# A change to a kernel

A Trainium2 kernel in raw Bass. Each change is traced through the code before it is run; then its result is given, and at the end why.

## The inputs

The reference program's inputs, by name, type and shape:

~~~text
L0_attn_x: float32 [16, 512, 128]
L0_attn_W_kv: float32 [128, 32]
L0_attn_g_kv: float32 [32]
L0_attn_W_kdec: float32 [32, 128]
L0_attn_W_vdec: float32 [32, 128]
L0_attn_W_q: float32 [128, 64]
L0_attn_W_qdec: float32 [64, 128]
L0_attn_W_krope: float32 [128, 512]
L0_attn_W_qrope: float32 [64, 512]
L0_attn_W_o: float32 [128, 128]
L0_ffn_router_w: float32 [16, 128]
L0_ffn_correction_bias: float32 [16]
L0_ffn_gate_w: float32 [16, 128, 32]
L0_ffn_up_w: float32 [16, 128, 32]
L0_ffn_down_w: float32 [16, 32, 128]
L0_ffn_shared_gate_w: float32 [256, 128]
L0_ffn_shared_up_w: float32 [256, 128]
L0_ffn_shared_down_w: float32 [128, 256]
~~~

## The kernel

This version passes the check below. Parts that the changes do not touch are left out, as marked.

~~~python
import concourse.bass as bass
from concourse import mybir
from contextlib import ExitStack
B, T, C = 16, 512, 128
NH, HD, RD = 16, 8, 32
FD = HD + RD
QR, KR = 64, 32
E, NG, HE = 16, 4, 32
EG = E // NG
TOPG, TOPK = 2, 4
HS = 256
P = 128
NT = T // P
RMS_EPS, LN_EPS = 1e-6, 1e-5
BH = P // FD
FR = BH * FD
SLOTS = (2 * NH + BH - 1) // BH * BH
FB = SLOTS // BH
HG = 4
GROUPS = NH // HG
PAIRS = NH // 2
SCALE = 1.0 / float(FD) ** 0.5
HIDDEN = -1e30
SLOT = 32
VW = HD + 1
PS = 5
MAX_STEPS = (((0, 3, 0),), ((0, 2, 0), (0, 0, 384)), ((1, 3, 0),), ((1, 2, 0), (1, 0, 384)),
             ((0, 1, 0), (1, 1, 256)))
EXP_STEPS = (((0, 0, 0),), ((0, 1, 0), (0, 3, 384)), ((1, 0, 0),), ((1, 1, 0), (1, 3, 384)),
             ((0, 2, 0), (1, 2, 256)))
SB = PS * PAIRS
HALVES = 2
CHUNKS = 6
AHEAD = 13
def steady_steps():
    at = [[] for _ in range(SB)]
    def put(step, *item):
        at[step].append(item)
    put(0, "load_x", 1, 0, 0)
    put(0, "load_residual", -1, 0, 0)
    for n in range(CHUNKS):
        put(n // 2, "stack", 0, 1, n)
        put(22 + n, "stack", 1, 0, n)
    put(1, "turn_x", 1, 0, 0)
    put(2, "latents", 1, 0, 0)
    put(5, "values", 0, 0, 0)
    for t, (k, q, c, f) in enumerate(((3, 4, 5, (7, 8, 9)), (6, 8, 9, (12, 13, 14)),
                                      (10, 11, 14, (16, 17, 18)), (15, 16, 17, (19, 20, 21)))):
        put(k, "k_rope", 1, t, 0)
        put(q, "q_rope", 1, t, 0)
        put(c, "contents", 1, t, 0)
        for n in range(3):
            put(f[n], "features", 1, t, n)
    for g in range(GROUPS):
        put((10 * g + 13) % SB, "pv", 0 if 10 * g + 13 < SB else -1, g, 0)
        put((10 * g + 15) % SB, "turn", 0 if 10 * g + 15 < SB else -1, g, 0)
        put((10 * g - 3) % SB, "rows", 0 if g else 1, g, 0)
    put(6, "turn_heads", -1, 0, 0)
    put(7, "project_out", -1, 0, 0)
    put(9, "x1", -1, 0, 0)
    put(11, "turn_x1", -1, 0, 0)
    put(12, "logits", -1, 0, 0)
    for n in range(7):
        put(21 + 2 * n, "route", -1, n, 0)
    steps = []
    for n in range(SB):
        m = n + AHEAD
        steps.append(("max", m // SB, m % SB // PS, m % PS))
        steps += at[n]
        steps.append(("exp", 0, n // PS, n % PS))
    return steps
STEADY = steady_steps()
ITEMS = {phase: [item for item in STEADY if item[1] in batches] for phase, batches in
         (("before", (1,)), ("first", (0, 1)), ("steady", (-1, 0, 1)), ("last", (-1, 0)), ("after", (-1,)))}
SCRATCH = ("turn_x", "latents", "k_rope", "q_rope", "contents", "features", "turn_heads",
           "project_out", "turn_x1", "logits")
SCRATCH_BANKS = (2, 3)
def scratch_uses(b, phase):
    def uses(p):
        return [item for item in ITEMS[p] if item[0] in SCRATCH]
    n0, n1, n2, n3 = (len(uses(p)) // 2 for p in ("before", "first", "steady", "last"))
    start = {"before": 0, "first": n0, "steady": n2 * (b - 1) + (n0 + n1), "last": n0 + n1 + n2 * (B - 2),
             "after": n0 + n1 + n2 * (B - 2) + n3}[phase]
    return {item: (n % 2, start + (n // 2 + 1)) for n, item in enumerate(uses(phase))}
def slots_of(n, i, half):
    heads = [h for h in range(NH * half // HALVES, NH * (half + 1) // HALVES) if (n * NH + h) % BH == i]
    return heads[0], heads[-1] + 1, (n * NH + heads[0]) // BH, (n * NH + heads[-1]) // BH + 1
STACKED = 16 * CHUNKS * BH
FE = E * HE
FH = FE + HS
HB = FH // P
ROUTED = FE // P
def chunk_items():
    items = []
    for n, block in enumerate([*range(ROUTED, HB), *range(ROUTED)]):
        items.append(("hidden", n, block))
        if n >= HB - NT:
            items.append(("down", n - (HB - NT), 0))
        if n == 3:
            items.append(("split", 0, 0))
    items += [("weights", 0, 0), ("norm", 0, 0)]
    return items
CHUNK_ITEMS = chunk_items()
def count_of(c):
    return c // 2 + 1
def after(engine, semaphore, value):
    if not isinstance(value, int) or value > 0:
        engine.wait_ge(semaphore, value)
def mla_moe_kernel(nc, x, w_qkv, w_kvdec, g_kv, w_qdec, w_krope, w_qrope, w_o, router, bias,
                   gate, up, down, sgate, sup, sdown, cos, sin, out, x1_dram, x1t_dram, cw_dram):
    f32, f32r, bf16 = mybir.dt.float32, mybir.dt.float32r, mybir.dt.bfloat16
    ALU, ACT, AX = mybir.AluOpType, mybir.ActivationFunctionType, mybir.AxisListType
    ctx = ExitStack()
    def sb(name, shape, dt=f32):
        return ctx.enter_context(nc.sbuf_tensor(name, shape, dt))
    def sem(name):
        return ctx.enter_context(nc.semaphore(name))
    with ctx:
# ... lines 119 to 133 left out
        lower = sb("lower", [P, E, E])
# ... lines 135 to 150 left out
        va = sb("va", [P, NT, NH * VW + SLOT - VW])
        probs = sb("probs", [P, 2, 2 * PS, T])
        nm = sb("nm", [P, 2, NT, HG])
        rows = sb("rows", [HG, 1, 2, T], f32r)
        ot = sb("ot", [P, T])
# ... lines 156 to 168 left out
        gmask = sb("gmask", [P, NT, NG])
        masked = sb("masked", [P, NT, E])
        above = sb("above", [P, E, E])
        equal = sb("equal", [P, E, E])
        rank = sb("rank", [P, NT, E])
# ... lines 174 to 176 left out
        psum = ctx.enter_context(nc.psum_tensor("psum", [P, 8, T], f32))
# ... lines 178 to 180 left out
        CONSTS = 9
# ... lines 182 to 194 left out
        s_mxr = sem("maxima_taken")
        s_nmt = sem("maxima_transposed")
        s_mh = sem("max_hi_ready")
        s_ml = sem("max_lo_ready")
        s_row = [sem(f"max_rows_placed{g}") for g in range(GROUPS)]
        s_st = sem("scores_made")
        s_exp = sem("exponentials_ready")
        s_msk = sem("future_zeroed")
        s_pv = sem("values_weighted")
        s_oc = sem("weighted_copied")
        s_otr = sem("weighted_transposed")
        s_rs = sem("inverse_sums_ready")
        s_on = sem("heads_normalised")
        s_var = sem("variance_ready")
        s_rstd = sem("rstd_ready")
        s_x1 = sem("x1_ready")
        s_cw = sem("expert_weights_ready")
        s_kept = sem("x1_stored")
        s_keptt = sem("x1t_stored")
        s_keptw = sem("expert_weights_stored")
        s_dve = sem("dve_chain")
        arena = probs[:, :, :, :].rearrange("p a s t -> p (a s t)")
        taken = [0]
        def view(size):
            taken[0] += size
            return arena[:, taken[0] - size:taken[0]]
# ... lines 221 to 261 left out
        def _(sp):
            for dst, src in ((wqkv[:, :], w_qkv), (wkvd[QR:QR + KR, 0:2 * P], w_kvdec), (gkv[QR:QR + KR, :], g_kv),
# ... lines 264 to 267 left out
                             (sin_sb[:, :, :], sin.rearrange("(n p) d -> p n d", p=P))):
                sp.dma_start(dst, src).then_inc(s_w, 16)
            def attend(b, phase):
                use = scratch_uses(b, phase)
                for item in ITEMS[phase]:
                    kind, d, u, k = item
                    c = b + d
                    if kind == "load_x":
                        after(sp, s_qct, c)
                        sp.dma_start(xn[:, :, :], x[c].rearrange("(n p) d -> p n d", p=P)).then_inc(s_x, 16)
                    elif kind == "load_residual":
                        after(sp, s_x1, NT * c)
                        sp.dma_start(xr[:, :, :], x[c].rearrange("(n p) d -> p n d", p=P)).then_inc(s_xr, 16)
                    elif kind == "stack":
                        if k == 0:
                            if u == 0:
                                n, made = use[("features", 1, NT - 1, 2)]
                                after(sp, s_read[n], made)
                            after(sp, s_exp, SB * c - (SB // 2 if u == 0 else 0))
                        n, part = k // 3, k % 3
                        stack, source = ((ks, (hi, lo, hi)), (qs, (hi, hi, lo)))[n]
                        for i in range(BH):
                            h0, h1, f0, f1 = slots_of(n, i, u)
                            sp.dma_start(stack[part * FD:part * FD + FD, h0:h1:BH, :].bitcast(f32),
                                         source[part][i * FD:i * FD + FD, f0:f1, :].bitcast(f32)).then_inc(s_stk[u], 16)
                    elif kind == "rows":
                        after(sp, s_mh, GROUPS * c + u + 1)
                        after(sp, s_ml, GROUPS * c + u + 1)
                        for n in range(2):
                            sp.dma_start(qs[3 * FD + n:3 * FD + n + 1, HG * u:HG * u + HG, :].bitcast(f32),
                                         rows[:, 0, n, :].bitcast(f32)).then_inc(s_row[u], 16)
                    elif kind == "turn_x1":
                        after(sp, s_x1, NT * c + NT)
                        sp.dma_start(x1_dram[c].rearrange("(n p) d -> p n d", p=P), x1[:, :, :]).then_inc(s_kept, 16)
                    elif kind == "logits":
                        n, made = use[("turn_x1", -1, 0, 0)]
                        after(sp, s_read[n], made)
                        sp.dma_start(x1t_dram[c], x1t[:, :]).then_inc(s_keptt, 16)
                    elif kind == "route" and u == 6:
                        after(sp, s_cw, c + 1)
                        sp.dma_start(cw_dram[c], cw[:, :, :].rearrange("p n e -> p (n e)")).then_inc(s_keptw, 16)
# ... lines 309 to 317 left out
            sp.wait_ge(s_keptw, 16 * B)
            sp.wait_ge(s_pv, GROUPS * B)
            for dst, src in ((w_in[:, 0, :], gate), (w_in[:, 1, :], up), (w_in[:, 2, 0:HS], sgate), (w_in[:, 2, HS:], sup),
                             (wdn[:, 0:FE].rearrange("p (k c) -> p k c", c=C), down.rearrange("(k p) c -> p k c", p=P)),
                             (wdn[:, FE:].rearrange("p (k c) -> p k c", c=C), sdown.rearrange("(k p) c -> p k c", p=P))):
                sp.dma_start(dst, src).then_inc(s_we, 16)
            def chunk(c, q):
                if not isinstance(c, int) or c + 1 < B:
                    after(sp, s_u, HB * c)
                    after(sp, s_ct, c)
                    sp.dma_start(xdt[1 - q], x1t_dram[c + 1]).then_inc(s_dxt[1 - q], 16)
                    sp.dma_start(cwd[1 - q].rearrange("p n e -> p (n e)"), cw_dram[c + 1]).then_inc(s_dxt[1 - q], 16)
                    after(sp, s_zd, c)
                    sp.dma_start(xd[1 - q], x1_dram[c + 1].rearrange("(n p) d -> p n d", p=P)).then_inc(s_dx[1 - q], 16)
                if not isinstance(c, int) or c >= 1:
                    after(sp, s_od, NT * c)
                    sp.dma_start(out[c - 1].rearrange("(n p) d -> p n d", p=P), yd[1 - q]).then_inc(s_out[1 - q], 16)
# ... lines 335 to 348 left out
        def _(pool):
            pool.memset(ident[:, :], 0.0).then_inc(s_zero, 1)
            pool.memset(identb[:, :], 0.0).then_inc(s_zero, 1)
            pool.memset(maskb[:, :], 0.0).then_inc(s_zero, 1)
            pool.memset(lower[:, :, :], 0.0).then_inc(s_zero, 1)
            pool.memset(feat[:, :, 2 * NH:, :], 0.0).then_inc(s_zero, 1)
            pool.memset(ones[:, :], 1.0).then_inc(s_const, 1)
# ... lines 356 to 364 left out
            def attend(b, phase):
                use = scratch_uses(b, phase)
                for item in ITEMS[phase]:
                    kind, d, u, k = item
                    c = b + d
                    if kind == "contents":
                        if u == 0:
                            after(pool, s_va, c)
                        after(pool, s_ms, NT * c + u + 1)
                        pool.tensor_tensor(out=rr[:, u:u + 1], in0=ms[:, u:u + 1], in1=mhalf[:, 0:1],
                                           op=ALU.pow).then_inc(s_rr, 1)
                    elif kind in ("k_rope", "q_rope"):
                        n = kind == "q_rope"
                        bank, made = use[item]
                        after(pool, s_read[bank], made)
                        rope = feat[:, u % 2, NH * n:NH * n + NH, HD:]
                        pool.tensor_tensor(out=rope, in0=rope, in1=turned[n][:, :, :], op=ALU.add).then_inc(s_rope, 1)
                    elif kind == "values":
                        after(pool, s_pv, GROUPS * c)
                        after(pool, s_vn, NT * c + NT)
                        pool.tensor_tensor(out=va[:, :, 0:NH * VW].rearrange("p n (h d) -> p n h d", h=NH)[:, :, :, 0:HD],
                                           in0=vn[:, :, :, :], in1=rr[:, :].unsqueeze(2).unsqueeze(3).to_broadcast([P, NT, NH, HD]),
                                           op=ALU.mult).then_inc(s_va, 1)
                    elif kind == "exp" and k == PS - 1:
                        after(pool, s_msk, 3 * (PAIRS * c + u))
                        after(pool, s_exp, PS * (PAIRS * c + u) + PS)
                        pool.tensor_tensor(out=tick[:, 1:2], in0=mhalf[:, 0:1], in1=mhalf[:, 0:1], op=ALU.add)
                        at = probs[:, (u // 2) % 2, :, :]
                        s = PS * (u % 2)
                        for part in (at[:, s:s + 4, 0:P], at[:, s + 1:s + 4:2, 3 * P:4 * P],
                                     at[:, s + 4, :].rearrange("p (a c) -> p a c", a=2)[:, :, 0:P]):
                            pool.affine_select(out=part, in_=part, compare_op=ALU.is_ge, fill=0.0, base=0,
                                               pattern=[[0, part.shape[1]], [1, P]],
                                               channel_multiplier=-1).then_inc(s_msk, 1)
                    elif kind == "x1":
                        after(pool, s_var, c + 1)
                        pool.tensor_tensor(out=rstd[:, :], in0=ve[:, :], in1=mhalf[:, :], op=ALU.pow).then_inc(s_rstd, 1)
            attend(-1, "before")
            attend(0, "first")
            attend(1, "steady")
            with pool.Fori(2, B - 1) as b:
                attend(b, "steady")
            attend(B - 1, "last")
            attend(B, "after")
# ... lines 409 to 416 left out
            def chunk(c, q):
                if not isinstance(c, int) or c >= 1:
                    after(pool, s_vd, c)
                    pool.tensor_tensor(out=rstd[:, :], in0=ve[:, :], in1=mhalf[:, :], op=ALU.pow).then_inc(s_rd, 1)
# ... lines 421 to 432 left out
        def _(act):
            act.wait_ge(s_const, CONSTS)
            def attend(b, phase):
                use = scratch_uses(b, phase)
                for item in ITEMS[phase]:
                    kind, d, u, k = item
                    c = b + d
                    if item in use:
                        n, made = use[item]
                        bank = psum[:, SCRATCH_BANKS[n], :]
                    if kind == "turn_x":
                        after(act, s_made[n], made)
                        act.activation(xt[:, :], bank, ACT.Copy).then_inc(s_read[n], 1)
                    elif kind == "latents":
                        after(act, s_made[n], made)
                        act.activation(qct[:, :], bank[0:QR + KR, :], ACT.Copy).then_inc(s_qct, 1)
                        act.activation(sq[:, :], bank[0:QR + KR, :], ACT.Square).then_inc(s_read[n], 1)
                    elif kind == "contents":
                        after(act, s_va, c)
                        after(act, s_rr, NT * c + u + 1)
                        parts = bank[:, 0:3 * P].rearrange("p (n h d) -> p n h d", n=3, h=NH)
                        act.activation(vn[:, u, :, :], parts[:, 2, :, :], ACT.Copy).then_inc(s_vn, 1)
                        act.activation(feat[:, u % 2, NH:2 * NH, 0:HD], parts[:, 0, :, :], ACT.Copy)
                        act.activation(feat[:, u % 2, 0:NH, 0:HD], parts[:, 1, :, :], ACT.Copy,
                                       scale=rr[:, u:u + 1]).then_inc(s_read[n], 1)
                    elif kind == "features":
                        if u == 0 and k == 0:
                            for half in range(HALVES):
                                after(act, s_stk[half], STACKED * c)
                        after(act, s_made[n], made)
                        f0, f1 = 4 * k, min(4 * k + 4, FB)
                        act.activation(hi[0:FR, f0:f1, u * P:u * P + P],
                                       bank[0:FR, 0:(f1 - f0) * P].rearrange("p (f t) -> p f t", t=P),
                                       ACT.Copy).then_inc(s_hi, 1)
                    elif kind == "exp":
                        m = PS * u + k
                        if m % (2 * PS) == 0:
                            after(act, s_pv, GROUPS * c + u // 2 - 1)
                        after(act, s_st, SB * c + m + 1)
                        act.activation(probs[:, (u // 2) % 2, PS * (u % 2) + k, :], psum[:, 4 + m % 2, :], ACT.Exp,
                                       scale=SCALE).then_inc(s_exp, 1)
                    elif kind == "rows":
                        after(act, s_row[(u - 1) % GROUPS], 32 * c + 32 if u else 32 * c)
                        after(act, s_nmt, GROUPS * c + u + 1)
                        act.activation(rows[:, 0, 0, :], psum[0:HG, 7, :], ACT.Copy).then_inc(s_mh, 1)
                    elif kind == "pv":
                        after(act, s_otr, GROUPS * c + u)
                        after(act, s_pv, GROUPS * c + u + 1)
                        act.activation(ot[:, :], psum[:, 6, :], ACT.Copy).then_inc(s_oc, 1)
                    elif kind == "turn_heads":
                        after(act, s_keptt, 16 * c)
                        after(act, s_made[n], made)
                        act.activation(ont[:, :], bank, ACT.Copy).then_inc(s_read[n], 1)
                    elif kind == "turn_x1":
                        after(act, s_made[n], made)
                        act.activation(x1t[:, :], bank, ACT.Copy).then_inc(s_read[n], 1)
                    elif kind == "logits":
                        after(act, s_cw, c)
                        after(act, s_made[n], made)
                        act.activation(sc[:, :, :], bank[:, 0:NT * E].rearrange("p (n e) -> p n e", n=NT), ACT.Exp,
                                       scale=-1.0).then_inc(s_read[n], 1)
# ... lines 494 to 500 left out
            act.wait_ge(s_we, 16 * 6)
            act.activation(w_hi, w_in, ACT.Copy).then_inc(s_wh, 1)
            act.wait_ge(s_pick, 3)
            act.activation(picks_r, picks, ACT.Copy).then_inc(s_wh, 1)
            def chunk(c, q):
                for kind, n, block in CHUNK_ITEMS:
                    if kind == "split" and (not isinstance(c, int) or c + 1 < B):
                        after(act, s_dxt[1 - q], 32 * count_of(c + 1))
                        after(act, s_u, HB * c)
                        act.activation(x_hi[1 - q], xdt[1 - q], ACT.Copy).then_inc(s_xh, 1)
                    elif kind == "weights" and (not isinstance(c, int) or c + 1 < B):
                        after(act, s_ct, c + 2)
                        act.activation(cw_hi[1 - q], psum[0:E, 4, :], ACT.Copy).then_inc(s_ch, 1)
                    elif kind == "hidden" and (not isinstance(c, int) or 0 <= c < B):
                        after(act, s_hu, HB * c + n - 1)
                        after(act, s_g, HB * c + n + 1)
                        act.activation(act_out[n % 2], psum[:, n % 2, :], ACT.Silu).then_inc(s_act, 1)
            chunk(-1, 1)
            chunk(0, 0)
# ... lines 520 to 526 left out
            chunk(B - 1, 1)
            chunk(B, 0)
        @block.vector
        def _(dve):
            dve.memset(ks[96:P, :, :].bitcast(f32), 1.0).then_inc(s_const, 1)
            dve.memset(va[:, :, :], 1.0).then_inc(s_const, 1)
            dve.wait_ge(s_w, 16 * 11)
            dve.tensor_scalar(wkvg[QR:QR + KR, :], wkvd[QR:QR + KR, 0:2 * P], gkv[QR:QR + KR, 0:1], None,
                              ALU.mult).then_inc(s_const, 1)
            LINKS = 37
            def attend(b, phase):
                use = scratch_uses(b, phase)
                linked = [0]
                def link(ins):
                    linked[0] += 1
                    ins.then_inc(s_dve, 1)
                    after(dve, s_dve, LINKS * (b - 1) + linked[0])
                def ranks(out_, mine, other, gt, eq, low):
                    dve.tensor_tensor(gt, other, mine, ALU.is_gt)
                    link(dve.tensor_tensor(eq, other, mine, ALU.is_equal))
                    link(dve.tensor_tensor(eq, eq, low, ALU.mult))
                    link(dve.tensor_tensor(gt, gt, eq, ALU.add))
                    link(dve.tensor_reduce(out_, gt, AX.X, ALU.add))
                for item in ITEMS[phase]:
                    kind, d, u, k = item
                    c = b + d
                    if item in use:
                        n, made = use[item]
                        bank = psum[:, SCRATCH_BANKS[n], :]
                    if kind in ("k_rope", "q_rope"):
                        which = kind == "q_rope"
                        after(dve, s_rope, 2 * (NT * c + u - 1) + which + 1)
                        after(dve, s_made[n], made)
                        src = bank.rearrange("p (h d) -> p h d", h=NH)
                        H = RD // 2
# ... lines 562 to 567 left out
                    elif kind == "contents":
                        after(dve, s_made[n], made)
                        dve.tensor_scalar(ms[:, u:u + 1], bank[:, 3 * P:3 * P + 1], 1.0 / KR, RMS_EPS,
                                          ALU.mult, ALU.add).then_inc(s_ms, 1)
                    elif kind == "features":
                        after(dve, s_hi, 3 * (NT * c + u) + k + 1)
# ... lines 574 to 576 left out
                                          hi[0:FR, f0:f1, u * P:u * P + P].bitcast(f32), ALU.subtract).then_inc(s_read[n], 1)
                    elif kind == "max":
                        m = PS * u + k
                        g = u // 2
                        if m % (2 * PS) == 0:
                            after(dve, s_nmt, GROUPS * c + g - 1)
                        after(dve, s_mx, SB * c + m + 1)
                        if k == PS - 1:
                            a = dve.tensor_reduce(nm[:, g % 2, 1, 2 * (u % 2):2 * (u % 2) + 2],
                                                  psum[:, m % 2, :].rearrange("p (a c) -> p a c", a=2), AX.X, ALU.max, negate=True)
                        else:
                            for i, qt, c0 in MAX_STEPS[k]:
                                h = 2 * (u % 2) + i
                                a = dve.tensor_reduce(nm[:, g % 2, qt, h:h + 1], psum[:, m % 2, c0:c0 + (qt + 1) * P],
                                                      AX.X, ALU.max, negate=True)
                        a.then_inc(s_mxr, 1)
                    elif kind == "rows":
                        after(dve, s_mh, GROUPS * c + u + 1)
                        dve.tensor_tensor(rows[:, 0, 1, :], psum[0:HG, 7, :], rows[:, 0, 0, :].bitcast(f32),
                                          ALU.subtract).then_inc(s_ml, 1)
                    elif kind == "turn":
                        after(dve, s_otr, GROUPS * c + u + 1)
                        heads = psum[:, 7, :].rearrange("p (n h c) -> p n h c", n=NT, h=HG)
                        dve.reciprocal(rs[:, :, :].unsqueeze(3), heads[:, :, :, HD:HD + 1]).then_inc(s_rs, 1)
                        after(dve, s_rs, GROUPS * c + u + 1)
                        dve.tensor_tensor(on[:, :, HG * u:HG * u + HG, :], heads[:, :, :, 0:HD],
                                          rs[:, :, :].unsqueeze(3).to_broadcast([P, NT, HG, HD]),
                                          ALU.mult).then_inc(s_on, 1)
                    elif kind == "project_out":
                        after(dve, s_xr, 16 * c + 16)
                        after(dve, s_made[n], made)
                        dve.tensor_tensor(z[:, :, :], bank.rearrange("p (n d) -> p n d", n=NT), xr[:, :, :],
                                          ALU.add).then_inc(s_read[n], 1)
                        after(dve, s_read[n], made)
                        for t in range(NT):
# ... lines 612 to 616 left out
                        link(a)
                        dve.tensor_scalar(ve[:, :].unsqueeze(2), mv[:, :, 1:2], LN_EPS, None, ALU.add).then_inc(s_var, 1)
                    elif kind == "x1":
                        after(dve, s_rstd, c + 1)
                        after(dve, s_kept, 16 * c)
                        for t in range(NT):
                            dve.tensor_scalar(x1[:, t, :], z[:, t, :], mv[:, t, 0:1], rstd[:, t:t + 1], ALU.subtract,
                                              ALU.mult).then_inc(s_x1, 1)
                    elif kind == "route" and u == 0:
                        n, made = use[("logits", -1, 0, 0)]
# ... lines 627 to 635 left out
                        dve.tensor_tensor(s1, a0, a1, ALU.min)
                        dve.tensor_tensor(s2, a2, a3, ALU.max)
                        link(dve.tensor_tensor(s3, a2, a3, ALU.min))
                        dve.tensor_tensor(s4, s0, s2, ALU.min)
                        link(dve.tensor_tensor(s5, s1, s3, ALU.max))
                        link(dve.tensor_tensor(s1, s0, s2, ALU.max))
                        link(dve.tensor_tensor(s3, s4, s5, ALU.max))
                        link(dve.tensor_tensor(s0, s1, s3, ALU.add))
                    elif kind == "route" and u == 1:
                        gs = t2[:, 0, :].rearrange("p (n g) -> p n g", n=NT)
                        NG2 = [P, NT, NG, NG]
                        gt, eq = (v[:, 0:NG, :].rearrange("p n (g f) -> p n g f", g=NG) for v in (above, equal))
                        ranks(gmask[:, :, :], gs.unsqueeze(3).to_broadcast(NG2), gs.unsqueeze(2).to_broadcast(NG2),
                              gt, eq, lower[:, 0:NG, 0:NG].unsqueeze(1).to_broadcast(NG2))
                        link(dve.tensor_scalar(gmask[:, :, :], gmask[:, :, :], TOPG - 0.5, -3e38, ALU.is_gt, ALU.mult))
                        link(dve.tensor_tensor(masked[:, :, :].rearrange("p n (g e) -> p (n g) e", g=NG),
                                               sbias[:, :, :].rearrange("p n (g e) -> p (n g) e", g=NG),
                                               gmask[:, :, :].rearrange("p n g -> p (n g)").unsqueeze(2).to_broadcast([P, NT * NG, EG]),
                                               ALU.add))
                    elif kind == "route" and u < 6:
                        v = masked[:, u - 2, :]
                        ranks(rank[:, u - 2, :], v.unsqueeze(2).to_broadcast([P, E, E]), v.unsqueeze(1).to_broadcast([P, E, E]),
                              above[:, :, :], equal[:, :, :], lower[:, :, :])
                    elif kind == "route":
                        link(dve.tensor_scalar(rank[:, :, :], rank[:, :, :], TOPK - 0.5, None, ALU.is_lt))
                        link(dve.tensor_tensor(rank[:, :, :], rank[:, :, :], sc[:, :, :], ALU.mult))
                        link(dve.tensor_reduce(wsum[:, 0, :], rank[:, :, :], AX.X, ALU.add))
                        link(dve.tensor_scalar(wsum[:, 0, :], wsum[:, 0, :], 1e-20, None, ALU.add))
                        link(dve.reciprocal(wsum[:, 1, :], wsum[:, 0, :]))
                        after(dve, s_keptw, 16 * c)
                        dve.tensor_tensor(cw[:, :, :], rank[:, :, :], wsum[:, 1, :].unsqueeze(2).to_broadcast([P, NT, E]),
                                          ALU.mult).then_inc(s_cw, 1)
                assert linked[0] in (0, LINKS)
            attend(-1, "before")
            attend(0, "first")
# ... lines 671 to 677 left out
            DLINKS = 2
            def chunk(c, q):
                def link(ins, n):
                    ins.then_inc(s_dvd, 1)
                    after(dve, s_dvd, DLINKS * (c - 1) + n)
                for kind, n, block in CHUNK_ITEMS:
# ... lines 684 to 690 left out
                    elif kind == "hidden" and (not isinstance(c, int) or 0 <= c < B):
                        after(dve, s_act, HB * c + n + 1)
                        after(dve, s_u, HB * c + n + 1)
                        h = hid[q][block]
                        dve.tensor_tensor(h, psum[:, 2 + n % 2, :], act_out[n % 2], ALU.mult).then_inc(s_hu, 1)
                        if block < ROUTED:
                            after(dve, s_hu, HB * c + n + 1)
                            after(dve, s_cb, ROUTED * c + block + 1)
                            dve.tensor_tensor(h, psum[:, 4 + block % 2, :], h, ALU.mult).then_inc(s_hid, 1)
                    elif kind == "norm" and (not isinstance(c, int) or c >= 1):
                        after(dve, s_dx[1 - q], 16 * count_of(c - 1))
                        after(dve, s_dn, NT * c)
                        dve.tensor_tensor(zd[1 - q], psum[:, 6 + 1 - q, :].rearrange("p (n d) -> p n d", n=NT), xd[1 - q],
                                          ALU.add).then_inc(s_zd, 1)
                        after(dve, s_zd, c)
                        for t in range(NT):
# ... lines 707 to 711 left out
                        link(a, 2)
                        dve.tensor_scalar(ve[:, :].unsqueeze(2), mv[:, :, 1:2], LN_EPS, None, ALU.add).then_inc(s_vd, 1)
                        after(dve, s_out[1 - q], 16 * (count_of(c - 1) - 1))
                        after(dve, s_rd, c)
                        for t in range(NT):
                            dve.tensor_scalar(yd[1 - q][:, t, :], zd[1 - q][:, t, :], mv[:, t, 0:1], rstd[:, t:t + 1],
                                              ALU.subtract, ALU.mult).then_inc(s_od, 1)
            chunk(-1, 1)
            chunk(0, 0)
# ... lines 721 to 730 left out
        def _(pe):
            pe.wait_ge(s_w, 16 * 11)
            pe.wait_ge(s_const, CONSTS)
            def attend(b, phase):
                use = scratch_uses(b, phase)
                def wait_use(item):
                    after(pe, s_read[use[item][0]], use[item][1])
                for item in ITEMS[phase]:
# ... lines 739 to 750 left out
                    elif kind == "latents":
                        wait_use(("turn_x", d, 0, 0))
                        pe.matmul(bank[0:QR + KR, :], wqkv[:, :], xt[:, :], start=True, stop=True).then_inc(s_made[n], 1)
                    elif kind == "k_rope":
                        pe.matmul(bank, xt[:, at], wkr[:, :], start=True, stop=True).then_inc(s_made[n], 1)
                    elif kind == "q_rope":
                        if u == 0:
                            wait_use(("latents", d, 0, 0))
                        pe.matmul(bank, qct[0:QR, at], wqr[:, :], start=True, stop=True).then_inc(s_made[n], 1)
                    elif kind == "contents":
                        pe.matmul(bank[:, 0:P], qct[0:QR, at], wqd[:, :], start=True, stop=True)
                        pe.matmul(bank[:, P:3 * P], qct[QR:QR + KR, at], wkvg[QR:QR + KR, :], start=True, stop=True)
                        pe.matmul(bank[:, 3 * P:3 * P + 1], sq[QR:QR + KR, at], ones[QR:QR + KR, :],
                                  start=True, stop=True).then_inc(s_made[n], 1)
                    elif kind == "features":
                        if k == 0:
# ... lines 767 to 769 left out
                        for f in range(4 * k, min(4 * k + 4, FB)):
                            a = pe.transpose(bank[0:FR, (f - 4 * k) * P:(f - 4 * k) * P + P],
                                             tile[:, f * FR:f * FR + FR], ident[:, :])
                        a.then_inc(s_made[n], 1)
                    elif kind == "max":
                        m = PS * u + k
                        if m % (SB // HALVES) == 0:
                            half = m // (SB // HALVES)
                            after(pe, s_stk[half], STACKED * c + STACKED)
                        after(pe, s_mxr, SB * c + m - 1)
                        for i, qt, c0 in MAX_STEPS[k]:
                            w = (qt + 1) * P
                            dst = psum[:, m % 2, c0:c0 + w]
                            pe.matmul(dst, qs[0:3 * FD, 2 * u + i, qt * P:qt * P + P],
                                      ks[0:3 * FD, 2 * u + i, 0:w], start=True, stop=False)
                            a = pe.matmul(dst[:, w - P:w], identb[:, :], maskb[:, :], start=False, stop=True)
                        a.then_inc(s_mx, 1)
                    elif kind == "rows":
                        after(pe, s_mxr, SB * c + 2 * PS * (u + 1))
                        after(pe, s_ml, GROUPS * c + u)
                        after(pe, s_on, GROUPS * c + u - 1)
                        for qt in range(NT):
                            a = pe.matmul(psum[0:HG, 7, qt * P:qt * P + P], nm[:, u % 2, qt, :], ident[:, :],
                                          start=True, stop=True)
                        a.then_inc(s_nmt, 1)
                    elif kind == "exp":
                        m = PS * u + k
                        if m % (2 * PS) == 0:
                            after(pe, s_row[u // 2], 32 * c + 32)
                        after(pe, s_exp, SB * c + m - 1)
                        for i, kt, c0 in EXP_STEPS[k]:
                            h = 2 * u + i
                            w = T - kt * P
                            a = pe.matmul(psum[:, 4 + m % 2, c0:c0 + w], ks[0:3 * FD + 2, h, kt * P:kt * P + P],
                                          qs[0:3 * FD + 2, h, kt * P:T], start=True, stop=True)
                        a.then_inc(s_st, 1)
                    elif kind == "pv":
                        if u == 0:
                            after(pe, s_va, c + 1)
                        after(pe, s_msk, 6 * (GROUPS * c + u) + 6)
                        after(pe, s_oc, GROUPS * c + u)
                        for kt in range(NT):
                            for j in range(HG):
                                i, s = j % 2, PS * (j // 2)
                                slot, c0 = ((s + 4, 2 * P * i) if kt == 2 else
                                            (s + 2 * i + (kt > 0), 3 * P if kt == 3 else 0))
                                w = T - kt * P
                                h = HG * u + j
                                a = pe.matmul(psum[SLOT * j:SLOT * j + SLOT, 6, kt * P:T], va[:, kt, h * VW:h * VW + SLOT],
                                              probs[:, u % 2, slot, c0:c0 + w], start=kt == 0, stop=kt == NT - 1)
                        a.then_inc(s_pv, 1)
                    elif kind == "turn":
                        after(pe, s_oc, GROUPS * c + u + 1)
                        after(pe, s_ml, GROUPS * c + u + 2 if phase != "after" else GROUPS * B)
                        after(pe, s_on, GROUPS * c + u)
                        for qt in range(NT):
                            a = pe.transpose(psum[:, 7, qt * P:qt * P + P], ot[:, qt * P:qt * P + P], ident[:, :])
                        a.then_inc(s_otr, 1)
                    elif kind == "turn_heads":
                        after(pe, s_on, GROUPS * c + GROUPS)
                        for t in range(NT):
                            a = pe.transpose(bank[:, t * P:t * P + P], on[:, t, :, :].rearrange("p h d -> p (h d)"), ident[:, :])
                        a.then_inc(s_made[n], 1)
                    elif kind == "project_out":
                        wait_use(("turn_heads", d, 0, 0))
                        for t in range(NT):
                            a = pe.matmul(bank[:, t * P:t * P + P], ont[:, t * P:t * P + P], wo[:, :], start=True, stop=True)
                        a.then_inc(s_made[n], 1)
                    elif kind == "turn_x1":
# ... lines 839 to 842 left out
                    elif kind == "logits":
                        wait_use(("turn_x1", d, 0, 0))
                        for t in range(NT):
                            a = pe.matmul(bank[:, t * E:t * E + E], x1t[:, t * P:t * P + P], rw[:, :], start=True, stop=True)
# ... lines 847 to 853 left out
            attend(B, "after")
            pe.wait_ge(s_mxr, SB * B)
            pe.wait_ge(s_exp, SB * B)
            pe.wait_ge(s_on, GROUPS * B)
            pe.wait_ge(s_cw, B)
            pe.wait_ge(s_we, 16 * 6)
            pe.wait_ge(s_wl, 1)
            pe.wait_ge(s_wh, 2)
            def split_product(dst, cols, q):
                which, at = cols // T, slice(cols % T, cols % T + P)
                pe.matmul(dst, w_hi[:, which, at], x_hi[q], start=True, stop=False)
                pe.matmul(dst, w_hi[:, which, at], x_lo[q], start=False, stop=False)
                return pe.matmul(dst, w_lo[:, which, at], x_hi[q], start=False, stop=True)
            def chunk(c, q):
                for kind, n, block in CHUNK_ITEMS:
# ... lines 869 to 874 left out
                    elif kind == "hidden" and (not isinstance(c, int) or 0 <= c < B):
# ... lines 876 to 879 left out
                        after(pe, s_act, HB * c + n - 1)
                        split_product(psum[:, n % 2, :], at, q).then_inc(s_g, 1)
                        after(pe, s_hu, HB * c + n - 1)
                        split_product(psum[:, 2 + n % 2, :], at + step, q).then_inc(s_u, 1)
                        if block < ROUTED:
                            if block == 0:
# ... lines 886 to 889 left out
                            pe.matmul(dst, picks_r[:, cols], cw_hi[q], start=True, stop=False)
                            pe.matmul(dst, picks_r[:, cols], cw_lo[q], start=False, stop=True).then_inc(s_cb, 1)
                    elif kind == "down" and (not isinstance(c, int) or c >= 1):
                        if n == 0:
# ... lines 894 to 911 left out
def kernel(**inputs):
# ... lines 913 to 945 left out
    for name, v in arrays.items():
        sent["in_" + name] = _np.ascontiguousarray(v)
        args.append(nc.dram_tensor("in_" + name, v.shape, f32, kind="ExternalInput").ap())
    args.append(nc.dram_tensor("out_0", (B, T, C), f32, kind="ExternalOutput").ap())
    args.append(nc.dram_tensor("x1_kept", (B, T, C), f32, kind="Internal").ap())
    args.append(nc.dram_tensor("x1t_kept", (B, C, T), f32, kind="Internal").ap())
    args.append(nc.dram_tensor("weights_kept", (B, P, NT * E), f32, kind="Internal").ap())
# ... lines 953 to 956 left out
~~~

## The check

Each version is built for the chip and then run in the instruction-level simulator with its race detector on. The run must end, and the outputs must be finite and agree with the reference within bounds. A version can fail by a data race, a semaphore race, a deadlock, NaN or inf, wrong values, a read of memory that it has not written, or a refusal by the build. The simulator fills memory that was never written with NaN and refuses most reads of bytes that still belong to an earlier tile.

## Change 1, to the kernel above

~~~diff
--- before.py
+++ after.py
@@ -40,12 +40,12 @@
     put(0, "load_residual", -1, 0, 0)
     for n in range(CHUNKS):
         put(n // 2, "stack", 0, 1, n)
-        put(22 + n, "stack", 1, 0, n)
+        put(20 + n // 2, "stack", 1, 0, n)
     put(1, "turn_x", 1, 0, 0)
     put(2, "latents", 1, 0, 0)
     put(5, "values", 0, 0, 0)
-    for t, (k, q, c, f) in enumerate(((3, 4, 5, (7, 8, 9)), (6, 8, 9, (12, 13, 14)),
-                                      (10, 11, 14, (16, 17, 18)), (15, 16, 17, (19, 20, 21)))):
+    for t, (k, q, c, f) in enumerate(((3, 4, 4, (8, 9, 9)), (5, 6, 7, (11, 12, 13)),
+                                      (10, 11, 12, (14, 15, 16)), (13, 14, 15, (17, 18, 19)))):
         put(k, "k_rope", 1, t, 0)
         put(q, "q_rope", 1, t, 0)
         put(c, "contents", 1, t, 0)
@@ -58,10 +58,10 @@
     put(6, "turn_heads", -1, 0, 0)
     put(7, "project_out", -1, 0, 0)
     put(9, "x1", -1, 0, 0)
-    put(11, "turn_x1", -1, 0, 0)
-    put(12, "logits", -1, 0, 0)
+    put(20, "turn_x1", -1, 0, 0)
+    put(21, "logits", -1, 0, 0)
     for n in range(7):
-        put(21 + 2 * n, "route", -1, n, 0)
+        put(24 + 2 * n, "route", -1, n, 0)
     steps = []
     for n in range(SB):
         m = n + AHEAD
@@ -82,6 +82,8 @@
     start = {"before": 0, "first": n0, "steady": n2 * (b - 1) + (n0 + n1), "last": n0 + n1 + n2 * (B - 2),
              "after": n0 + n1 + n2 * (B - 2) + n3}[phase]
     return {item: (n % 2, start + (n // 2 + 1)) for n, item in enumerate(uses(phase))}
+MAX_BANKS = (0, 1, 6)
+MAX_FREE = {m % 3: m + 1 - SB for m in range(SB - 3, SB)}
 def slots_of(n, i, half):
     heads = [h for h in range(NH * half // HALVES, NH * (half + 1) // HALVES) if (n * NH + h) % BH == i]
     return heads[0], heads[-1] + 1, (n * NH + heads[0]) // BH, (n * NH + heads[-1]) // BH + 1
@@ -208,6 +210,10 @@
         s_var = sem("variance_ready")
         s_rstd = sem("rstd_ready")
         s_x1 = sem("x1_ready")
+        s_pool = sem("pool_chain")
+        s_above = sem("rank_terms_ready")
+        s_rank = sem("ranks_ready")
+        s_compared = sem("experts_compared")
         s_cw = sem("expert_weights_ready")
         s_kept = sem("x1_stored")
         s_keptt = sem("x1t_stored")
@@ -396,6 +402,14 @@
                             pool.affine_select(out=part, in_=part, compare_op=ALU.is_ge, fill=0.0, base=0,
                                                pattern=[[0, part.shape[1]], [1, P]],
                                                channel_multiplier=-1).then_inc(s_msk, 1)
+                    elif kind == "route" and 2 <= u < 6:
+                        n = NT * c + u - 2
+                        after(pool, s_compared, n + 1)
+                        pool.tensor_tensor(out=equal[:, :, :], in0=equal[:, :, :], in1=lower[:, :, :],
+                                           op=ALU.mult).then_inc(s_pool, 1)
+                        after(pool, s_pool, n + 1)
+                        pool.tensor_tensor(out=above[:, :, :], in0=above[:, :, :], in1=equal[:, :, :],
+                                           op=ALU.add).then_inc(s_above, 1)
                     elif kind == "x1":
                         after(pool, s_var, c + 1)
                         pool.tensor_tensor(out=rstd[:, :], in0=ve[:, :], in1=mhalf[:, :], op=ALU.pow).then_inc(s_rstd, 1)
@@ -478,7 +492,7 @@
                     elif kind == "pv":
                         after(act, s_otr, GROUPS * c + u)
                         after(act, s_pv, GROUPS * c + u + 1)
-                        act.activation(ot[:, :], psum[:, 6, :], ACT.Copy).then_inc(s_oc, 1)
+                        act.activation(ot[:, :], psum[:, 7, :], ACT.Copy).then_inc(s_oc, 1)
                     elif kind == "turn_heads":
                         after(act, s_keptt, 16 * c)
                         after(act, s_made[n], made)
@@ -533,7 +547,7 @@
             dve.wait_ge(s_w, 16 * 11)
             dve.tensor_scalar(wkvg[QR:QR + KR, :], wkvd[QR:QR + KR, 0:2 * P], gkv[QR:QR + KR, 0:1], None,
                               ALU.mult).then_inc(s_const, 1)
-            LINKS = 37
+            LINKS = 21
             def attend(b, phase):
                 use = scratch_uses(b, phase)
                 linked = [0]
@@ -541,12 +555,6 @@
                     linked[0] += 1
                     ins.then_inc(s_dve, 1)
                     after(dve, s_dve, LINKS * (b - 1) + linked[0])
-                def ranks(out_, mine, other, gt, eq, low):
-                    dve.tensor_tensor(gt, other, mine, ALU.is_gt)
-                    link(dve.tensor_tensor(eq, other, mine, ALU.is_equal))
-                    link(dve.tensor_tensor(eq, eq, low, ALU.mult))
-                    link(dve.tensor_tensor(gt, gt, eq, ALU.add))
-                    link(dve.tensor_reduce(out_, gt, AX.X, ALU.add))
                 for item in ITEMS[phase]:
                     kind, d, u, k = item
                     c = b + d
@@ -583,11 +591,11 @@
                         after(dve, s_mx, SB * c + m + 1)
                         if k == PS - 1:
                             a = dve.tensor_reduce(nm[:, g % 2, 1, 2 * (u % 2):2 * (u % 2) + 2],
-                                                  psum[:, m % 2, :].rearrange("p (a c) -> p a c", a=2), AX.X, ALU.max, negate=True)
+                                                  psum[:, MAX_BANKS[m % 3], :].rearrange("p (a c) -> p a c", a=2), AX.X, ALU.max, negate=True)
                         else:
                             for i, qt, c0 in MAX_STEPS[k]:
                                 h = 2 * (u % 2) + i
-                                a = dve.tensor_reduce(nm[:, g % 2, qt, h:h + 1], psum[:, m % 2, c0:c0 + (qt + 1) * P],
+                                a = dve.tensor_reduce(nm[:, g % 2, qt, h:h + 1], psum[:, MAX_BANKS[m % 3], c0:c0 + (qt + 1) * P],
                                                       AX.X, ALU.max, negate=True)
                         a.then_inc(s_mxr, 1)
                     elif kind == "rows":
@@ -645,18 +653,32 @@
                         gs = t2[:, 0, :].rearrange("p (n g) -> p n g", n=NT)
                         NG2 = [P, NT, NG, NG]
                         gt, eq = (v[:, 0:NG, :].rearrange("p n (g f) -> p n g f", g=NG) for v in (above, equal))
-                        ranks(gmask[:, :, :], gs.unsqueeze(3).to_broadcast(NG2), gs.unsqueeze(2).to_broadcast(NG2),
-                              gt, eq, lower[:, 0:NG, 0:NG].unsqueeze(1).to_broadcast(NG2))
+                        mine, other = gs.unsqueeze(3).to_broadcast(NG2), gs.unsqueeze(2).to_broadcast(NG2)
+                        after(dve, s_rank, NT * c)
+                        dve.tensor_tensor(gt, other, mine, ALU.is_gt)
+                        link(dve.tensor_tensor(eq, other, mine, ALU.is_equal))
+                        link(dve.tensor_tensor(eq, eq, lower[:, 0:NG, 0:NG].unsqueeze(1).to_broadcast(NG2), ALU.mult))
+                        link(dve.tensor_tensor(gt, gt, eq, ALU.add))
+                        link(dve.tensor_reduce(gmask[:, :, :], gt, AX.X, ALU.add))
                         link(dve.tensor_scalar(gmask[:, :, :], gmask[:, :, :], TOPG - 0.5, -3e38, ALU.is_gt, ALU.mult))
                         link(dve.tensor_tensor(masked[:, :, :].rearrange("p n (g e) -> p (n g) e", g=NG),
                                                sbias[:, :, :].rearrange("p n (g e) -> p (n g) e", g=NG),
                                                gmask[:, :, :].rearrange("p n g -> p (n g)").unsqueeze(2).to_broadcast([P, NT * NG, EG]),
                                                ALU.add))
-                    elif kind == "route" and u < 6:
-                        v = masked[:, u - 2, :]
-                        ranks(rank[:, u - 2, :], v.unsqueeze(2).to_broadcast([P, E, E]), v.unsqueeze(1).to_broadcast([P, E, E]),
-                              above[:, :, :], equal[:, :, :], lower[:, :, :])
                     elif kind == "route":
+                        if u >= 3:
+                            n = NT * c + u - 3
+                            after(dve, s_above, n + 1)
+                            dve.tensor_reduce(rank[:, u - 3, :], above[:, :, :], AX.X, ALU.add).then_inc(s_rank, 1)
+                        if u < 6:
+                            n = NT * c + u - 2
+                            v = masked[:, u - 2, :]
+                            mine, other = v.unsqueeze(2).to_broadcast([P, E, E]), v.unsqueeze(1).to_broadcast([P, E, E])
+                            after(dve, s_rank, n)
+                            dve.tensor_tensor(above[:, :, :], other, mine, ALU.is_gt)
+                            dve.tensor_tensor(equal[:, :, :], other, mine, ALU.is_equal).then_inc(s_compared, 1)
+                    if kind == "route" and u == 6:
+                        after(dve, s_rank, NT * c + NT)
                         link(dve.tensor_scalar(rank[:, :, :], rank[:, :, :], TOPK - 0.5, None, ALU.is_lt))
                         link(dve.tensor_tensor(rank[:, :, :], rank[:, :, :], sc[:, :, :], ALU.mult))
                         link(dve.tensor_reduce(wsum[:, 0, :], rank[:, :, :], AX.X, ALU.add))
@@ -776,10 +798,10 @@
                         if m % (SB // HALVES) == 0:
                             half = m // (SB // HALVES)
                             after(pe, s_stk[half], STACKED * c + STACKED)
-                        after(pe, s_mxr, SB * c + m - 1)
+                        after(pe, s_mxr, SB * c + (m - 2 if m >= 3 else MAX_FREE[m]))
                         for i, qt, c0 in MAX_STEPS[k]:
                             w = (qt + 1) * P
-                            dst = psum[:, m % 2, c0:c0 + w]
+                            dst = psum[:, MAX_BANKS[m % 3], c0:c0 + w]
                             pe.matmul(dst, qs[0:3 * FD, 2 * u + i, qt * P:qt * P + P],
                                       ks[0:3 * FD, 2 * u + i, 0:w], start=True, stop=False)
                             a = pe.matmul(dst[:, w - P:w], identb[:, :], maskb[:, :], start=False, stop=True)
@@ -807,7 +829,8 @@
                         if u == 0:
                             after(pe, s_va, c + 1)
                         after(pe, s_msk, 6 * (GROUPS * c + u) + 6)
-                        after(pe, s_oc, GROUPS * c + u)
+                        after(pe, s_ml, GROUPS * c + u + 2 if phase != "after" else GROUPS * B)
+                        after(pe, s_on, GROUPS * c + u)
                         for kt in range(NT):
                             for j in range(HG):
                                 i, s = j % 2, PS * (j // 2)
@@ -815,13 +838,11 @@
                                             (s + 2 * i + (kt > 0), 3 * P if kt == 3 else 0))
                                 w = T - kt * P
                                 h = HG * u + j
-                                a = pe.matmul(psum[SLOT * j:SLOT * j + SLOT, 6, kt * P:T], va[:, kt, h * VW:h * VW + SLOT],
+                                a = pe.matmul(psum[SLOT * j:SLOT * j + SLOT, 7, kt * P:T], va[:, kt, h * VW:h * VW + SLOT],
                                               probs[:, u % 2, slot, c0:c0 + w], start=kt == 0, stop=kt == NT - 1)
                         a.then_inc(s_pv, 1)
                     elif kind == "turn":
                         after(pe, s_oc, GROUPS * c + u + 1)
-                        after(pe, s_ml, GROUPS * c + u + 2 if phase != "after" else GROUPS * B)
-                        after(pe, s_on, GROUPS * c + u)
                         for qt in range(NT):
                             a = pe.transpose(psum[:, 7, qt * P:qt * P + P], ot[:, qt * P:qt * P + P], ident[:, :])
                         a.then_inc(s_otr, 1)
~~~

### Trace

1. Hunks in order.
- Schedule: next-batch half-0 `stack` moves from steps 22..27 to 20..22. The (k, q, c, f) tuples change; contents for t=0 moves from 5 to 4 and its features to 8, 9, 9.
- `turn_x1`/`logits` move to 20/21 and `route` to 24..36. The unchanged `put(5, "values", 0, 0, 0)` stands between these edits.
- `MAX_BANKS`, `MAX_FREE`: three PSUM banks 0, 1, 6 for max.
- New semaphores `s_pool`, `s_above`, `s_rank`, `s_compared`.
- Pool gains two `tensor_tensor` per route u=2..5 on `equal`, `above`, `lower`.
- ACT `pv` copies bank 7 instead of 6.
- DVE: LINKS 37 to 21, max reads by `MAX_BANKS`, route split between engines.
- PE: max waits and banks, `pv` into bank 7, and the `s_ml`/`s_on` waits moved from `turn` to `pv`.

2. Stack. For d=1, u=0 at step 20, c=b+1, SP waits for the last features read (step 19) and `s_exp` at 40(b+1)-20 = 40b+20, meaning exps m=0..19 of batch b are complete. Those are the last readers of heads 0..7, and their max reads came earlier through the rows. Max m=0 of the next batch is at step 27 and waits `s_stk[0]`. In "before", c=0 gives a negative value and no wait on `s_exp`, with no earlier exps to protect. This is sound.

3. `feat` reuse. Could t=3 overwrite `feat[1]` while t=1 is still being transposed? `k_rope` t=3 is at step 13, and so is features (1,2). The t loop inserts t=1's features before t=3's k_rope. On DVE, features waits `s_hi`, which follows ACT's wait on `s_made`, so the transposes are complete. Contents t=3 on ACT is at 15, after its own features copy at 13. For t=2, k_rope at 10 follows features t=0 at 9. Order holds.

4. Contents against values, since contents t=0 crossed step 5. Pool lines: `if u == 0: after(pool, s_va, c)` under contents, and under values the only increment, `.then_inc(s_va, 1)`, once per batch.
- attend(-1, "before"): only d=1 items, so contents has c=0. `after` with 0 issues no wait. Values (d=0) is absent. `s_va` = 0 at the end.
- attend(0, "first"): items with d 0 and 1. At step 4 the list holds q_rope t=0, then contents t=0 with d=1, so c=1: Pool waits `s_va` >= 1. Values for batch 0 is in step 5, later in the same Pool stream.

5. Question: can anything else raise `s_va` to 1? The printed code increments it only in Pool's values. Pool has one instruction stream, and a wait there holds everything behind it; the Trainium skill's architecture page gives each engine one stream with its own program counter. The values instruction that would satisfy the wait is therefore never reached. Before the change, both items were in step 5 and `put(5, "values", ...)` ran before the t loop, so values came first and the wait was already met.

6. Spread of the stop. ACT's contents also does `after(act, s_va, c)` with c=1 at step 4, so ACT stalls too. Pool's exp mask for n=4 comes after the step's items, so `s_msk` stays 0. PE's `pv` g=0 at step 13 needs `s_msk` >= 6. No engine can advance past this. Values itself would need only `s_pv` >= 0 and `s_vn` >= 4, which attend(-1) supplies; only its queue position is wrong. In a middle batch, b=5, the wait would be `s_va` >= 6 before values 5 makes it 6, the same cycle.

7. Max banks. The range 37..39 gives `MAX_FREE` = {1: -2, 2: -1, 0: 0}. For m=0 the previous user of bank 0 is m=39, so 40c; m=1 follows m=37, 40c-2; m=2 follows 38, 40c-1. For m=3, `m - 2` = 1 means m=0 is reduced. Bank 6 no longer has another attend user in printed lines. All counts agree.

8. Bank 7 shared by rows, pv and turn. `pv` u waits `s_ml` at 4c+u+2, so rows u+1 is consumed, and `s_on` at 4c+u, so turn u-1 is consumed. Turn waits `s_oc` at 4c+u+1, so ACT's copy is done. Rows u+2 at step 10u+17 comes after turn at 10u+15 and waits `s_on` at 4c+u+1. For u=3, rows 0 of the next batch is at step 37, before pv at step 3. No overlap appears.

9. Route. For u=2, DVE writes `above`, `equal` and raises `s_compared` to 4c+1; Pool multiplies, waits `s_pool`, adds, raises `s_above`; at u=3 DVE reduces, `s_rank` = 4c+1, then waits n=4c+1 before overwriting. The u=6 reduce brings 4c+4, which is waited for. `above` is written by a DVE instruction without its own increment; its follower in the FIFO carries it, and the Vector page says the next op starts after the pipe empties. Pool operands are all SBUF. LINKS: four removed ranks at four links each, 37-16 = 21. It agrees.

10. Scratch use: 26 d=1 items and 4 d=-1 items remain, so the halves 13 and 15 keep their parity. Some PE, DVE and later attend, chunk and kernel lines are left out; none printed as left out falls in the Pool contents or values branches.

11. Weighing. The certain fault is Pool waiting at contents t=0, batch 1, for its own later values of batch 0. It holds on every schedule and is met in the fifth step of the first full batch. Nothing traced before that point races or reads unwritten data, and raw instructions with explicit waits are legal to emit. The forecast is a hang.

Verdict before the run: it deadlocks (chance of passing: 3 in 100).

### Result

The version deadlocked.

~~~text
DeadlockException: Deadlock detected!
simulate(): machine quiescent with 16 timeline(s) still parked — deadlock:
  Core 0: PL waits for an instruction of its own.
  The program has branches, so an instruction said to be still to come may never run.
  Core 0: PL is stuck at I-538 (EventSemaphore, just before kernel.py:380): values_in_place (Sem113) is 0 and must be >= 1. PL I-546 (TensorTensor, kernel.py:391) would add 1, but comes 6 instructions after this wait, on the same engine; 3 more instructions would add to it.
  Core 0: DVE is stuck at I-2234 (TensorTensor, kernel.py:570): scratch0_made (Sem105) is 16 and must be >= 17. PE I-4255 (Matmult, kernel.py:781) would add 1, but PE is stuck at it; 43 more instructions would add to it.
  Core 0: ACT is stuck at I-1094 (EventSemaphore, just before kernel.py:468): values_in_place (Sem113) is 0 and must be >= 1. PL I-
~~~

## Trying a fix

Steps 4 to 6 found this: `values_in_place` (Sem113) is 0 and must be >= 1 for Pool's I-538 and ACT's I-1094, while Pool's own I-546 would raise it. Moving `values` to step 4, ahead of the loop's `contents`, supplies it and keeps the new feature schedule.

~~~diff
--- before.py
+++ after.py
@@ -44,5 +44,5 @@
     put(1, "turn_x", 1, 0, 0)
     put(2, "latents", 1, 0, 0)
-    put(5, "values", 0, 0, 0)
+    put(4, "values", 0, 0, 0)
     for t, (k, q, c, f) in enumerate(((3, 4, 4, (8, 9, 9)), (5, 6, 7, (11, 12, 13)),
                                       (10, 11, 12, (14, 15, 16)), (13, 14, 15, (17, 18, 19)))):
~~~

Pool now issues `values` of batch c before `contents` t=0 of batch c+1. Its wait for `s_pv` at 4c is met by `pv` of step 3, and `s_vn` comes from the batch before. Scratch numbering does not move. The remaining risk is a fault hidden behind the stop, in bank 7 sharing, the three max banks, the split route or left-out waits; the printed counts agree. Chance of passing: 87 in 100.

The patched version passed the check.

The run confirms that `values` at step 4 removes Pool's wait for its own later instruction, though the patched version was not run on a chip. The patch cures the fault and adds no wait. It keeps every retimed tuple and gives up nothing of the change, since it only moves `values` one step earlier. The bank 7 sharing, the three max banks and the split route passed together, and no run tested one of them alone.

## Why change 1 failed

The deciding rule is that a wait must not stand in front of the increment that alone can meet it, in the same engine's stream. It comes from the code and the message, with the Trainium skill's architecture page giving each engine one instruction stream with its own program counter. Before the change, the order of the `put` calls inside step 5 protected these lines. A chip would hang too: the skill's page on hangs lists unsatisfiable semaphore waits as a cause. Not run on a chip.

The trace in hindsight. The trace's forecast of a hang was right. Steps 4 and 5 decide it.

Step 9 is false where it says "the next op starts after the pipe empties": the Vector page says a next op that is not held starts earlier, and that the DRAIN is no data-visibility fence. So that clause does not close `above`, whose write carries no increment of its own; its follower in the FIFO carries it. The patched version keeps those lines; its simulator pass says nothing of the chip.

Step 6 names `pv` at step 13, but PE stops sooner: DVE lacks `scratch0_made` 17, the use of `q_rope` t=1 at step 6, and PE likely waits for ACT's read of contents t=0.

To carry over. When a schedule table is retimed, check each wait whose count needs an increment from the same engine: that increment must still come before the wait in the engine's emitted order, including the order of `put` calls within one step and the first batch. Check too that no chain of waits across several engines leads back to itself.
